# A change to a kernel

A Trainium2 kernel in raw Bass. Each change is traced through the code before it is run; then its result is given, and at the end why.

## The inputs

From the reference program:

~~~python
kernel_name = 'mk_decoder_preln_d4_seqx_r8_9fa614'
~~~

The reference program's inputs, by name, type and shape:

~~~text
x: float32 [8, 100, 128]
ctx_1024: float32 [8, 1444, 128]
L0_attn_Wq: float32 [128, 128]
L0_attn_Wk: float32 [32, 128]
L0_attn_Wv: float32 [32, 128]
L0_attn_Wo: float32 [128, 128]
L0_xattn_Wq: float32 [128, 128]
L0_xattn_Wk: float32 [128, 128]
L0_xattn_Wv: float32 [128, 128]
L0_xattn_gru_wih: float32 [384, 128]
L0_xattn_gru_whh: float32 [384, 128]
L0_xattn_gru_bih: float32 [384]
L0_xattn_gru_bhh: float32 [384]
L0_xattn_slot_norm_w: float32 [128]
L0_xattn_input_norm_w: float32 [128]
L0_ffn_Wg: float32 [8, 128, 128]
L0_ffn_Wu: float32 [8, 128, 128]
L0_ffn_Wd: float32 [8, 128, 128]
L0_ffn_Wr: float32 [128, 8]
L0_ffn_temperature: float32 [1]
L1_attn_w_qkvw: float32 [128, 512]
L1_attn_w_out: float32 [128, 128]
L1_xattn_Wq: float32 [128, 128]
L1_xattn_bq: float32 [128]
L1_xattn_Wk: float32 [128, 128]
L1_xattn_bk: float32 [128]
L1_xattn_Wv: float32 [128, 128]
L1_xattn_bv: float32 [128]
L1_xattn_Wo: float32 [128, 128]
L1_xattn_bo: float32 [128]
L1_ffn_clip_x: float32 [1]
L1_ffn_clip_down: float32 [1]
L1_ffn_w_gate: float32 [352, 128]
L1_ffn_w_up: float32 [352, 128]
L1_ffn_w_down: float32 [128, 352]
L2_attn_w_fc: float32 [128, 128]
L2_attn_w_proj: float32 [128, 128]
L2_attn_ln_g: float32 [128]
L2_attn_ln_b: float32 [128]
L2_xattn_Wk: float32 [128, 128]
L2_xattn_Wq: float32 [128, 128]
L2_xattn_Wv: float32 [128, 128]
L2_ffn_gate_weight: float32 [8, 128]
L2_ffn_ln_gamma: float32 [128]
L2_ffn_ln_beta: float32 [128]
L2_ffn_wi: float32 [8, 128, 512]
L2_ffn_wo: float32 [8, 512, 128]
L2_ffn_conf_w1: float32 [64, 128]
L2_ffn_conf_b1: float32 [64]
L2_ffn_conf_w2: float32 [1, 64]
L2_ffn_conf_b2: float32 [1]
L2_ffn_comp_w: float32 [1, 128]
L2_ffn_comp_b: float32 [1]
L3_attn_Wk: float32 [64, 128]
L3_attn_bk: float32 [64]
L3_attn_Wv: float32 [128, 128]
L3_attn_bv: float32 [128]
L3_attn_Wq: float32 [64, 128]
L3_attn_bq: float32 [64]
L3_attn_gamma: float32 [128]
L3_attn_beta: float32 [128]
L3_xattn_Wq: float32 [128, 128]
L3_xattn_Wk: float32 [128, 32]
L3_xattn_Wv: float32 [128, 32]
L3_xattn_Wo: float32 [128, 128]
L3_ffn_w1: float32 [512, 128]
L3_ffn_b1: float32 [512]
L3_ffn_w2: float32 [128, 512]
L3_ffn_b2: float32 [128]
~~~

## The kernel

This version passes the check below. Parts that the changes do not touch are left out, as marked.

~~~python
from contextlib import ExitStack
import concourse.bass as bass
from concourse import mybir
ALU = mybir.AluOpType
ACT = mybir.ActivationFunctionType
F32 = mybir.dt.float32
BF16 = mybir.dt.bfloat16
AX = mybir.AxisListType
B, T, D = 8, 100, 128
TOK = B * T
HALF = TOK // 2
HB = B // 2
# ... lines 13 to 25 left out
        self.eng, self.sem, self.n = eng, sem, 0
# ... lines 27 to 41 left out
    def sb(self, name, shape, dt=F32):
        return self.ctx.enter_context(self.nc.sbuf_tensor(f"{self.name}_{name}", shape, dt))
    def sem(self, name):
        if self.next == self.first + self.HALF_SEMS:
            raise ValueError(f"{self.name} has more semaphores than half of the stages' range")
        self.next += 1
        return self.ctx.enter_context(self.nc.semaphore(f"{self.name}_{name}", num=self.next - 1))
    def ps(self, name, shape, dt=F32):
        return self.ctx.enter_context(self.nc.psum_tensor(f"{self.name}_{name}", shape, dt))
def ln_sems(s, name="ln"):
    q = Names()
    q.var, q.root, q.norm = s.sem(name + "_var"), s.sem(name + "_root"), s.sem(name + "_norm")
    q.xT, q.xTs = s.sem(name + "_xT_in_psum"), s.sem(name + "_xT_in_sbuf")
    return q
def row_stats(nc, chain, m, rows, read_next=False):
    for b in rows:
        last = nc.vector.bn_stats(m.stats[:, b, :], m.X[:, b, :])
    chain.then(last)
    for b in rows:
        last = nc.vector.bn_aggr(m.mv[:, b, :], m.stats[:, b, :])
# ... lines 62 to 86 left out
    m.table_uses += 1
    nc.scalar.activation(m.spare[0:1, m.table_uses - 1:m.table_uses], m.ones[0:1, 0:1], func)
def ln_root(nc, act, m, q, n, then=None):
    act.wait_ge(q.var, 1)
# ... lines 91 to 99 stand in the diff
def ln_scalar(nc, act, m, q, banks, affine=None):
    for h in range(2):
        act.wait_ge(q.xT, HB * (h + 1))
        dst = m.XNT[:, h * HALF:(h + 1) * HALF]
        if affine is None:
            nc.scalar.copy(dst, banks[h][:, 0:HALF]).then_inc(q.xTs, 1)
        else:
            nc.scalar.activation(dst, banks[h][:, 0:HALF], ACT.Identity, bias=affine[1][:, 0:1],
                                 scale=affine[0][:, 0:1]).then_inc(q.xTs, 1)
NH, HD = 16, 8
NJ = 4
NG = NH // NJ
# ... lines 112 to 121 left out
KB = 3
# ... lines 123 to 148 left out
def attention_long(nc, m, name, wo, out):
# ... lines 150 to 163 left out
    with ExitStack() as ctx:
# ... lines 165 to 195 left out
        pM = s.ps("pM", [128, 3, 512])
        pS = s.ps("pS", [128, 3, 512])
        pO = s.ps("pO", [128, 512])
        pP = s.ps("pP", [128, 512])
        dch, gch = s.sem("vector_own"), s.sem("gpsimd_own")
        s_sel, s_rs = s.sem("selectors"), s.sem("remainder_tables")
        s_q, s_q1, s_qx, s_q2, s_q3 = [s.sem("queries_" + x) for x in ("psum", "term1", "rest", "term2", "term3")]
        s_qd, s_qs, s_qr = s.sem("query_terms_in_dram"), s.sem("query_rows"), s.sem("query_remainders")
        s_ks = s.sem("key_rows")
        s_fill, s_read = s.sem("job_psum"), s.sem("job_read")
        s_m, s_mr, s_nm, s_mx, s_add = [s.sem(x) for x in ("scores_for_max", "max_taken", "maxima", "maxima_split",
# ... lines 207 to 260 left out
        with nc.Block() as block:
            @block.sync
            def _(sp):
                def key_rows_back(b):
                    if b > KB:
                        sp.wait_ge(s_ks, 32 * (b - KB))
                    sp.wait_ge(s_s, 4 * NKT * (b - KB + 1))
# ... lines 268 to 276 left out
                def query_rows(b):
# ... lines 278 to 280 left out
                    if b >= 1:
                        sp.wait_ge(s_qs, 32 * b)
                    for a in range(2):
                        sp.dma_start(QS[64 * a:64 * a + MAXROW, b].rearrange("r i (g t) -> r (i g) t", g=NG),
                                     qd[i][:, :, a, :, x * T:(x + 1) * T].rearrange("k d i t -> (k d) i t"))\
                          .then_inc(s_qs, 16)
# ... lines 287 to 301 left out
                for h in range(2):
                    sp.wait_ge(s_done, h + 1)
                    rows = slice(h * HB, (h + 1) * HB)
                    sp.dma_start(out[rows].rearrange("b t d -> t b d"), m.X[:, rows, :]).then_inc(m.stored, 16)
                sp.wait_ge(m.stored, 32)
            @block.gpsimd
            def _(pool):
                chain = Chain(pool, gch)
                def remainders(b):
                    pool.wait_ge(s_qs, 32 * (b + 1))
# ... lines 312 to 355 left out
            def _(dve):
# ... lines 357 to 372 left out
                def maximum(n):
# ... lines 374 to 376 left out
                    if o // 2 in (REM_AT, REM_AT + 1):
                        k = o - 2 * REM_AT
                        nc.vector.tensor_reduce(NRP[:, b % 2, k:k + 1], v[0:64], AX.X, ALU.max, negate=True)\
                          .then_inc(s_mr, 1)
                    else:
                        p, i = (0, o // 2) if o < 2 * REM_AT else (1, o // 2 - REM_AT - 2)
                        a = 1 - o % 2
                        nc.vector.tensor_reduce(NMP[:, p, i // NC4, a, i % NC4:i % NC4 + 1], v, AX.X, ALU.max,
                                                negate=True).then_inc(s_mr, 1)
                def combine(u):
                    b, p = u // 2, u % 2
                    dve.wait_ge(s_mr, 2 * (PER * b + (REM_AT + 2 if p == 0 else PER)))
# ... lines 389 to 413 left out
                def block_rows(i):
                    rows = (range(B - 1), [B - 1])[i]
# ... lines 416 to 477 left out
            def _(act):
                ln_root(nc, act, m, q, 1, ACT.Exp)
                for i, (a, e) in enumerate(PARTS):
                    act.wait_ge(q.xT, (1, HB, B)[i])
                    nc.scalar.copy(m.XNT[:, a:e], pM[:, i, 0:e - a]).then_inc(q.xTs, 1)
                    act.wait_ge(s_q, i + 1)
                    nc.scalar.copy(QT[:, 0, a:e], pS[:, i, 0:e - a]).then_inc(s_q1, 1)
# ... lines 485 to 487 left out
                for p in range(2):
                    for r in range(4):
                        j, rows, first = 2 * p + r % 2, slice(32 * r, 32 * r + 32), 32 * r + 16 * p
# ... lines 491 to 506 left out
                def gelu(n):
# ... lines 508 to 513 left out
                    nc.scalar.activation(H[:, n % 2, :], pH[n % 2][:, 0:HALF], ACT.Gelu,
                                         bias=w["f3b1"][:, i:i + 1], scale=al[:, i:i + 1]).then_inc(s_g, 1)
                def exps(u, k):
                    for a in range(2):
# ... lines 518 to 523 left out
                        nc.scalar.activation(E[0:r, n % EB, :], score_bank(n)[0:r, 0:NG * T], ACT.Exp,
                                             scale=SCALE8).then_inc(s_e, 1)
                def out_copied(b):
# ... lines 527 to 529 left out
                    nc.scalar.copy(OC[:, :], pO[:, 0:NG * T]).then_inc(s_oc, 1)
                def maxima(u):
# ... lines 532 to 534 left out
                    nc.scalar.copy(NB[:, u % 2, :], pP[:, 0:NG * T]).then_inc(s_read, 1)
                def outT(b):
# ... lines 537 to 539 left out
                    nc.scalar.copy(OT[:, :], pP[:, 144:144 + T]).then_inc(s_read, 1)
# ... lines 541 to 564 left out
            def _(pe):
# ... lines 566 to 568 left out
                for i, (a, e) in enumerate(PARTS):
# ... lines 570 to 573 left out
                    pe.wait_ge(q.xTs, i + 1)
                    nc.tensor.matmul(pS[:, i, 0:e - a], wqp[:, :, :, :, :].rearrange("r d a i g -> r (d a i g)"),
                                     m.XNT[:, a:e], start=True, stop=True).then_inc(s_q, 1)
                def max_scores(n):
                    b, o = n // (2 * PER), n % (2 * PER)
                    if o == 0:
                        if b >= KB:
                            pe.wait_ge(s_ks, 32 * (b - KB + 1))
                        pe.wait_ge(s_qs, 32 * (b + 1))
                    if n >= 3:
                        pe.wait_ge(s_mr, n - 2)
# ... lines 585 to 608 left out
                def score(u, k, a):
# ... lines 610 to 615 left out
                    elif n >= 3:
                        pe.wait_ge(s_mr, 2 * DRAIN)
# ... lines 618 to 648 left out
                def turn(b):
                    fill(("TURN", b))
                    nc.tensor.transpose(pP[:, 144:144 + T], ON[:, :], m.ident[0:T, 0:T]).then_inc(s_fill, 1)
# ... lines 652 to 663 left out
                def turn_rows(i):
                    if i == 0:
                        pe.wait_ge(s_mr, 2 * DRAIN)
# ... lines 667 to 669 left out
                    for b in range(a, e):
                        pe.wait_ge(s_bn, b + 1)
                        c = b % HB * T
                        nc.tensor.transpose(pM[:, 0, c:c + T], m.XN[:, b, :], m.ident[0:T, 0:T]).then_inc(s_bt, 1)
# ... lines 674 to 743 left out
def attention_short(nc, m, name, wq, wk, wv, wo, spare, keys="self", bias=None, beside=None):
    causal = keys == "causal"
    VH = NH if causal else NJ
    KD = VH * HD
    EB = 4
    N = 2 * B
    with ExitStack() as ctx:
        s = Stage(nc, ctx, name)
        q = ln_sems(s)
        wT = s.sb("wT", [128, 4, 128])
# ... lines 754 to 762 left out
        QB = spare[:, 0:NG * TOK].rearrange("p (g t) -> p g t", g=NG)
        KB = spare[:, NG * TOK:2 * NG * TOK].rearrange("p (g t) -> p g t", g=NG)
        at = 2 * NG * TOK
        QN = spare[:, at:at + TOK]
        at += TOK
        if beside is None:
            KN = spare[:, at:at + TOK]
            at += TOK
            V = spare[0:T, at:at + B * VH * 32].rearrange("p (b h d) -> p b h d", b=B, h=VH)
        else:
            KN = m.XNT
# ... lines 774 to 776 left out
        BY_SCALAR = 6
        EARLY = len(EARLY_AT)
        ROOTS = N + 3
# ... lines 780 to 785 stand in the diff
        pS = s.ps("pS", [128, 2, 512])
        pO = s.ps("pO", [128, 2, 512])
        pX = s.ps("pX", [128, 512])
        pP = s.ps("pP", [128, 512])
        early_bank = [pO[:, 1, :], pP, pO[:, 0, :], pS[:, 0, :], pO[:, 1, :], pP, pO[:, 0, :], pS[:, 1, :], pS[:, 0, :]]
        bank_free_behind = [None, None, None, None, 0, 1, 2, None, 3]
        out_bank = [pP] * (B - 1) + [pM[:, 0, :]]
# ... lines 793 to 804 left out
        s_wT, s_w = s.sem("weights_transposed"), s.sem("weights_ready")
        s_cx, s_cxs = s.sem("context_turned"), s.sem("context_turned_sbuf")
        s_z, s_bg, s_bo, s_table = s.sem("buffers_cleared"), s.sem("masked_biases"), s.sem("bias_added"), s.sem("tables")
        s_q, s_k, s_v = s.sem("queries_psum"), s.sem("keys_psum"), s.sem("values_psum")
        s_qs, s_ks, s_vs = s.sem("queries_sbuf"), s.sem("keys_sbuf"), s.sem("values_sbuf")
        s_m, s_mr, s_mx = s.sem("scores_for_max"), s.sem("max_taken"), s.sem("maxima_split")
        s_nt, s_nb = s.sem("maxima_turned"), s.sem("maxima_sbuf")
        s_s, s_e, s_pv = s.sem("scores"), s.sem("exps"), s.sem("weighted")
        s_oc, s_tt, s_on = s.sem("out_sbuf"), s.sem("out_token_major"), s.sem("out_normalised")
# ... lines 814 to 828 stand in the diff
                if beside is not None:
                    beside[0](sp, m)
            @block.gpsimd
            def _(pool):
# ... lines 833 to 838 stand in the diff
                    pool.wait_ge(q.norm, B)
                for b in range(0, B, 2):
                    nc.gpsimd.memset(V[:, b:b + 2], 0.0)
                nc.gpsimd.memset(MXP[:], 0.0).then_inc(s_z, 1)
                if causal:
                    for b in range(B):
                        last = nc.gpsimd.tensor_tensor(m.X[:, b, :], m.X[:, b, :], bias[3][:, :], ALU.add)
# ... lines 846 to 865 left out
                if causal:
# ... lines 867 to 873 left out
            def _(dve):
                chain = Chain(dve, dch)
                def weights():
                    dve.wait_ge(s_wT, 4)
                    v = pX[:, :].rearrange("p (n c) -> p n c", n=4)
                    if causal:
                        nc.vector.tensor_copy(wT[:, :, :], v).then_inc(s_w, 1)
                        nc.vector.tensor_copy(mask16[:, 0, :], m.mask[:, 0, :])
                    else:
                        nc.vector.tensor_copy(wT[:, 0, :], v[:, 0, :])
                        nc.vector.tensor_copy(wT[:, 1, :].rearrange("p (j g d) -> p j g d", j=NJ, g=NG),
                                              v[:, 1, 0:KD].rearrange("p (j d) -> p j d", j=NJ).unsqueeze(2)
                                              .broadcast_to((128, NJ, NG, HD)))
                        nc.vector.tensor_copy(wT[:, 2, 0:KD], v[:, 2, 0:KD])
                        nc.vector.tensor_copy(wT[:, 3, :], v[:, 3, :]).then_inc(s_w, 1)
                ln_vector(nc, dve, chain, m, q, fresh=not causal, gap=weights)
                def query(h, i):
                    if i == 0:
                        dve.wait_ge(s_q, h + 1)
                    c = slice(h * HALF, (h + 1) * HALF)
                    src = pS[:, h, 0:HALF]
                    if i == 0 and causal:
                        nc.vector.tensor_scalar(QN[:, c], src, bias[0][:, 0:1], None, ALU.add).then_inc(s_qs, 1)
                    elif i == 0:
                        nc.vector.tensor_copy(QN[:, c], src).then_inc(s_qs, 1)
                    elif causal:
                        nc.vector.tensor_scalar(QB[:, i - 1, c], src, bias[0][:, 0:1], m.gmask[:, i - 1:i],
                                                ALU.add, ALU.mult).then_inc(s_qs, 1)
# ... lines 902 to 907 stand in the diff
                    dve.wait_ge(s_v, 1)
                    if causal:
                        for i in range(2):
                            last = nc.vector.tensor_tensor(
                                V[:, HB * i:HB * (i + 1), :, 0:HD],
                                pO[0:T, i, :].rearrange("t (b h d) -> t b h d", b=HB, d=HD),
                                bias[2][:, :].rearrange("t (h d) -> t h d", d=HD).unsqueeze(1)
                                .broadcast_to((T, HB, NH, HD)), ALU.add)
                    else:
                        last = nc.vector.tensor_copy(V[:, :, :, 0:HD], pO[0:T, 0, 0:B * KD]
                                                     .rearrange("t (b j d) -> t b j d", b=B, d=HD))
                    last.then_inc(s_vs, 1)
                def maximum(u):
# ... lines 921 to 927 stand in the diff
                        dve.wait_ge(s_nt, b - 1)
                    dve.wait_ge(s_mr, 2 * (b + 1))
                    term = MXP[:, b % 2, :, :].rearrange("t g (j c) -> t j g c", c=32)
# ... lines 931 to 935 left out
                def out_copied(b):
# ... lines 937 to 939 left out
                    nc.vector.tensor_copy(OC[:, b % 2, :], pO[:, b % 2, 0:NG * T]).then_inc(s_oc, 1)
                def normalised(b):
# ... lines 942 to 945 left out
                    nc.vector.tensor_tensor(ON[:, :].rearrange("t (h d) -> t h d", d=HD),
                                            out_bank[b][0:T, 0:D].rearrange("t (h d) -> t h d", d=HD),
                                            rden[:, :].unsqueeze(2).broadcast_to((T, NH, HD)),
# ... lines 949 to 962 left out
                def query_weights():
                    dve.wait_ge(s_w2, 1)
                    nc.vector.tensor_scalar(m.Mqk[:, :], pX[:, 0:D], gw["x0sw"][:, 0:1], float(D) ** -0.5,
                                            ALU.mult, ALU.mult).then_inc(s_wr, 1)
                def gru_copy(i):
                    dve.wait_ge(s_wt, i + 1)
                    nc.vector.tensor_copy((m.wihT, m.whhT)[i][:, :], (pX, pS[:, 1, :])[i][:, 0:3 * D])\
                      .then_inc(s_wc, 1)
                def gate_weights():
                    dve.wait_ge(s_w3, 1)
                    nc.vector.tensor_scalar(m.gate_w[:, :], pX[:, 0:3 * D], gw["x0iw"][:, 0:1], None, ALU.mult)
# ... lines 974 to 981 left out
                def context_roots():
# ... lines 983 to 985 left out
                    chain.then(nc.vector.scalar_tensor_tensor(out=m.ctx_r[:, :, :], in0=rc[:, :, :], scalar=0.5,
                                                              in1=m.ctx_r[:, :, :], op0=ALU.mult, op1=ALU.add))
                    nc.vector.tensor_tensor(m.ctx_tm[:, :, 0:KT_FULL, D], ss[:, :, 0:KT_FULL],
# ... lines 989 to 994 stand in the diff
                    for b in range(B):
                        if t == at(b, PROJ_AT):
                            residual(b)
                    if t < N:
# ... lines 999 to 1006 stand in the diff
                        if t == at(b, PV_AT):
                            out_copied(b)
                        if t == at(b, TM_AT):
# ... lines 1010 to 1032 left out
            def _(act):
                ln_root(nc, act, m, q, 1, ACT.Exp)
                if causal:
                    for h in range(2):
                        act.wait_ge(s_cx, h + 1)
# ... lines 1038 to 1062 stand in the diff
                        b = CONTEXT_ORDER[n]
                        if k == 0:
                            act.wait_ge(m.ctx_loaded[b], 32)
                            if n >= 1:
                                act.wait_ge(s_sq, n)
                        ins = nc.scalar.activation(junk[:, k, :], m.ctx_tm[:, b, k, 0:D], ACT.Square,
                                                   scale=float(D) ** -0.5, accum_out=ss[:, b, k:k + 1])
# ... lines 1070 to 1078 left out
                def maxima(b):
# ... lines 1080 to 1082 left out
                    nc.scalar.copy(NB[:, b % 2, :], pX[:, 0:NG * T]).then_inc(s_nb, 1)
                def exps(u):
# ... lines 1085 to 1087 left out
                    nc.scalar.activation(E[:, u % EB, :, :], pS[0:T, :, 0:NG * T], ACT.Exp,
                                         scale=SCALE8).then_inc(s_e, 1)
# ... lines 1090 to 1114 left out
            def _(pe):
                pe.wait_ge(m.loaded[name], m.load_total[name])
                for n in range(4):
                    nc.tensor.transpose(pX[:, n * 128:n * 128 + rows[n]], srcs[n][0:rows[n], :],
                                        m.ident[0:rows[n], 0:rows[n]]).then_inc(s_wT, 1)
                if causal:
                    for b in range(B):
                        pe.wait_ge(m.ctx_loaded[b], 32)
                        last = nc.tensor.transpose(pO[:, b // HB, (b % HB) * T:(b % HB + 1) * T],
# ... lines 1124 to 1179 stand in the diff
                        last = nc.tensor.matmul(pX[:, g * T:(g + 1) * T], MXP[:, b % 2, g, :], m.ident16[0:T, 0:T],
                                                start=(g == 0), stop=True, skip_group_check=True)
                    last.then_inc(s_nt, 1)
# ... lines 1183 to 1190 stand in the diff
                    if p == 0:
                        pe.wait_ge(s_nb, b + 1)
                    if u >= 1:
                        pe.wait_ge(s_e, u)
                    for a in range(2):
                        j = 2 * p + a
                        nc.tensor.matmul(pS[0:T, a, 0:NG * T], group_rows(KN, j)[:, tokens(b)],
                                         group_rows(QB, j)[:, :, tokens(b)], start=True, stop=False,
                                         skip_group_check=True)
                    for a in range(2):
                        j = 2 * p + a
                        nc.tensor.matmul(pS[0:T, a, 0:NG * T], group_rows(m.ones16, j)[:, 0:T],
                                         group_rows(NB, j)[:, b % 2, :], start=False, stop=True,
                                         skip_group_check=True).then_inc(s_s, 1)
                def weigh(b):
# ... lines 1206 to 1211 stand in the diff
                        for j in range(NJ):
                            e = E[:, (2 * b + j // 2) % EB, j % 2, :]
                            out = pO[32 * j:32 * j + 32, b % 2, 0:NG * T]
                            if causal:
# ... lines 1216 to 1221 left out
                            if g == NG - 1 or not causal:
                                ins.then_inc(s_pv, 1)
                def token_major(b):
                    pe.wait_ge(s_oc, b + 1)
                    if b == B - 1:
                        pe.wait_ge(s_mr, N)
                    elif b >= 1:
# ... lines 1229 to 1241 left out
                def early_context(i):
                    if i % 3 == 0:
                        pe.wait_ge(m.ctx_loaded[B - 3 + i // 3], 32)
                    if i == 1:
                        pe.wait_ge(s_ks, 2 * NQ)
                    elif i == 2:
                        pe.wait_ge(s_vs, 1)
                    elif i == 3:
                        pe.wait_ge(s_qs, NQ)
                    elif i == 7:
                        pe.wait_ge(s_qs, 2 * NQ)
# ... lines 1253 to 1258 left out
                def query_product():
                    pe.wait_ge(s_nb, B)
                    pe.wait_ge(m.loaded["L0x"], m.load_total["L0x"])
                    nc.tensor.matmul(pX[:, 0:D], gw["x0q"][:, :], gw["x0k"][:, :], start=True, stop=True)\
                      .then_inc(s_w2, 1)
                def gru_turned(i):
# ... lines 1265 to 1268 left out
                    for c in range(3):
                        last = nc.tensor.transpose((pX, pS[:, 1, :])[i][:, c * D:(c + 1) * D],
                                                   gw[("x0ih", "x0hh")[i]][:, c, :], m.ident[:, :])
                    last.then_inc(s_wt, 1)
                def gate_product():
                    pe.wait_ge(s_wr, 1)
                    pe.wait_ge(s_wc, 1)
                    nc.tensor.matmul(pX[:, 0:3 * D], gw["x0v"][:, :], m.wihT[:, :], start=True, stop=True)\
                      .then_inc(s_w3, 1)
                for t in range(LAST + 1):
                    for b in range(B):
                        if t == at(b, PROJ_AT):
# ... lines 1281 to 1286 stand in the diff
                        if t == 2 * b + NT_AT:
                            turn_maxima(b)
                    for b in range(B):
# ... lines 1290 to 1310 left out
    src = m.a["ctx_1024"]
# ... lines 1312 to 1314 left out
def slot_attention(nc, m):
# ... lines 1316 to 1320 left out
    SB = 5
# ... lines 1322 to 1328 left out
    with ExitStack() as ctx:
# ... lines 1330 to 1343 left out
        U = s.sb("U", [T, D])
# ... lines 1345 to 1347 left out
        pS = s.ps("pS", [128, SB, 512])
# ... lines 1349 to 1351 left out
        banks = {"U": pU, "G": pG, **{f"S{i}": pS[:, i, :] for i in range(SB)}}
# ... lines 1353 to 1357 left out
        s_q, s_qs = s.sem("q_psum"), s.sem("q_sbuf")
# ... lines 1359 to 1367 left out
        with nc.Block() as block:
# ... lines 1369 to 1530 left out
            def _(act):
# ... lines 1532 to 1537 left out
                def queries(n):
                    act.wait_ge(s_q, n + 1)
                    if n >= 2:
                        act.wait_ge(s_s, 3 * (n - 1))
                    nc.scalar.activation(QS[:, n % 2, :], pT[:, QT:QT + T], ACT.Copy,
                                         scale=w["x0iw"][:, 0:1]).then_inc(s_qs, 1)
                def exps(n, c):
# ... lines 1545 to 1547 left out
                    for k in range(4 * c, 4 * c + 4):
                        last = nc.scalar.activation(E[:, n % 3, k, :], E[:, n % 3, k, :], ACT.Exp,
                                                    scale=m.ctx_r[:, n % B, k:k + 1],
# ... lines 1551 to 1609 left out
            def _(pe):
# ... lines 1611 to 1627 left out
                def slots_turned(n):
                    pe.wait_ge(s_sn, n + 1)
                    if n >= 1:
                        pe.wait_ge(s_qs, n)
                    nc.tensor.transpose(pT[:, 0:T], m.XN[:, n % B, :], m.ident[0:T, 0:T])
                    nc.tensor.transpose(pT[:, T:2 * T], SN[:, n % 2, :], m.ident[0:T, 0:T]).then_inc(s_t, 1)
                def query(n):
                    pe.wait_ge(s_ts, n + 1)
                    nc.tensor.matmul(pT[:, QT:QT + T], Mqk[:, :], STs[:, n % 4, 1, :],
                                     start=True, stop=True).then_inc(s_q, 1)
                def scores(n):
                    pe.wait_ge(s_qs, n + 1)
# ... lines 1640 to 1727 left out
def mixture_golden(nc, m):
# ... lines 1729 to 1732 left out
    with ExitStack() as ctx:
# ... lines 1734 to 1750 left out
        with nc.Block() as block:
# ... lines 1752 to 1833 left out
            def _(act):
# ... lines 1835 to 1838 left out
                nc.scalar.activation(inh[:, :, :], pW[0:T, 0:B * NE].rearrange("p (b e) -> p b e", e=NE),
                                     ACT.Exp, scale=itemp[:, 0:1]).then_inc(s_ex, 1)
# ... lines 1841 to 1846 left out
                nc.scalar.activation(wz[:, :, :], dist[:, :, :], ACT.Exp, scale=-10.0).then_inc(s_fw, 1)
                nc.scalar.activation(fb[:, :, :], dist[:, :, :], ACT.Exp, scale=-1.0 / 0.3).then_inc(s_fw, 1)
# ... lines 1849 to 1852 left out
            def _(pe):
# ... lines 1854 to 1857 left out
                for b in range(B):
                    pe.wait_ge(q.xTs, 1 + b // HB)
# ... lines 1860 to 1888 left out
def attention_regrouped(nc, m):
# ... lines 1890 to 1895 left out
    with ExitStack() as ctx:
# ... lines 1897 to 1919 left out
        s_q, s_qs = s.sem("qkvw_psum"), s.sem("qkvw_sbuf")
        s_d = [s.sem("q_k_in_dram"), s.sem("v_w_in_dram")]
        s_l = [s.sem("q_k_regrouped"), s.sem("v_w_regrouped")]
        s_k, s_v = s.sem("k_heads_innermost"), s.sem("v_heads_innermost")
# ... lines 1924 to 1933 left out
        def rows(ap):
# ... lines 1935 to 1944 left out
        with nc.Block() as block:
            @block.sync
            def _(sp):
                def write(p, b):
                    sp.wait_ge(s_qs, B * p + b + 1)
# ... lines 1950 to 1972 left out
            def _(pool):
                for n in range(N):
                    pool.wait_ge(s_e, n + 1)
                    pool.wait_ge(s_v, 1 if n == 0 else 2)
# ... lines 1977 to 1981 left out
            def _(dve):
# ... lines 1983 to 1985 left out
                def products(n):
                    dve.wait_ge(s_k, 1 if n == 0 else 2)
# ... lines 1988 to 2011 left out
                def weighted(n):
                    dve.wait_ge(s_e, n + 1)
                    dve.wait_ge(s_v, 1 if n == 0 else 2)
# ... lines 2015 to 2055 left out
            def _(act):
                ln_root(nc, act, m, q, 1, ACT.Exp)
                ln_scalar(nc, act, m, q, [pT[:, 0, :], pT[:, 1, :]])
                for n in range(2 * B):
                    act.wait_ge(s_q, n + 1)
                    nc.scalar.copy(QK[:, n // B, n % B, :], pQ[0:T, n % 4, 0:256]).then_inc(s_qs, 1)
# ... lines 2062 to 2069 left out
                for n in range(N):
# ... lines 2071 to 2078 left out
                    nc.scalar.activation(E[:, n % 2, :], src, ACT.Exp, scale=2.0 ** -0.5).then_inc(s_e, 1)
# ... lines 2080 to 2087 left out
                for h in range(2):
                    act.wait_ge(s_t, h + 1)
                    nc.scalar.copy(m.XNT[:, h * HALF:(h + 1) * HALF], pT[:, h, 0:HALF]).then_inc(s_ts, 1)
                load_table(nc, m, ACT.Sqrt)
            @block.tensor
            def _(pe):
                ln_tensor(nc, pe, m, q, [pT[:, 0, :], pT[:, 1, :]])
                pe.wait_ge(m.loaded[name], m.load_total[name])
                pe.wait_ge(q.xTs, 2)
                for n in range(2 * B):
                    p, b = n // B, n % B
                    if n >= 4:
                        pe.wait_ge(s_qs, n - 3)
# ... lines 2101 to 2141 left out
def attention_wide(nc, m):
# ... lines 2143 to 2146 left out
    with ExitStack() as ctx:
# ... lines 2148 to 2157 left out
        U = s.sb("U", [T, D])
        UT = s.sb("UT", [128, T])
        pS = s.ps("pS", [128, 4, 512])
        pE = s.ps("pE", [128, 2, 512])
        pY = s.ps("pY", [128, 512])
        pO = s.ps("pO", [128, 512])
        vch = s.sem("vector_own")
        s_w, s_ws = s.sem("weights_psum"), s.sem("weights_ready")
        s_q, s_qs = s.sem("q_psum"), s.sem("q_sbuf")
# ... lines 2167 to 2319 left out
    for i, sem, dst in ((1, q2.norm, m.XN2 if dst2 is None else dst2), (0, q.norm, m.XN)):
# ... lines 2321 to 2331 left out
def attention_fixed_keys(nc, m):
# ... lines 2333 to 2336 left out
    with ExitStack() as ctx:
# ... lines 2338 to 2346 left out
        pS = s.ps("pS", [128, 4, 512])
# ... lines 2348 to 2443 left out
def mixture_top1(nc, m):
# ... lines 2445 to 2451 left out
    with ExitStack() as ctx:
# ... lines 2453 to 2466 left out
        G = s.sb("G", [T, B, D])
# ... lines 2468 to 2496 left out
        with nc.Block() as block:
# ... lines 2498 to 2601 left out
            def _(act):
# ... lines 2603 to 2632 left out
                def affine(e):
# ... lines 2634 to 2636 left out
                    nc.scalar.activation(XT[:, e % 2, :], pC[:, e % 2, 0:CAPACITY], ACT.Identity,
                                         bias=w["f2b"][:, 0:1], scale=w["f2g"][:, 0:1]).then_inc(s_xt, 1)
# ... lines 2639 to 2748 left out
def attention_delta_rule(nc, m):
# ... lines 2750 to 2752 left out
    with ExitStack() as ctx:
# ... lines 2754 to 2763 left out
        bias = s.sb("bias", [T, D])
# ... lines 2765 to 2768 left out
        U = s.sb("U", [T, 2, HB, D])
# ... lines 2770 to 2775 left out
        s_kq, s_kqs, s_v, s_vs = s.sem("k_q_psum"), s.sem("k_q_sbuf"), s.sem("v_psum"), s.sem("v_sbuf")
        s_kk, s_l = s.sem("k_k_and_k_q"), s.sem("masked")
        s_kc, s_lt = s.sem("k_k_sbuf"), s.sem("levels_masked")
        s_one, s_ks = s.sem("key_ones"), s.sem("key_rows")
# ... lines 2780 to 2787 left out
        with nc.Block() as block:
# ... lines 2789 to 2842 left out
            def _(act):
# ... lines 2844 to 2859 left out
                for h in range(2):
                    cols = slice(h * HALF, (h + 1) * HALF)
                    act.wait_ge(s_kq, 2 * h + 1)
                    nc.scalar.activation(KT[:, cols], pA[0:DS, h, 0:HALF], ACT.Identity,
                                         bias=w["a3bk"][:, 0:1]).then_inc(s_kqs, 1)
                    act.wait_ge(s_kq, 2 * h + 2)
                    nc.scalar.activation(QT[:, cols], pB[0:DS, h, 0:HALF], ACT.Identity,
                                         bias=w["a3bq"][:, 0:1]).then_inc(s_kqs, 1)
# ... lines 2868 to 2958 left out
def ffn_quantised(nc, m):
# ... lines 2960 to 2965 left out
    with ExitStack() as ctx:
        s = Stage(nc, ctx, name)
        q = ln_sems(s)
        ident16 = s.sb("ident16", [128, 128], BF16)
# ... lines 2970 to 3002 left out
        src = [(w["f1g"], i) for i in range(3)] + [(w["f1u"], i) for i in range(3)]
        def tile(buf, k):
            return buf[0:ROWS[k % 3], k, :]
        with nc.Block() as block:
# ... lines 3007 to 3107 left out
            def _(act):
# ... lines 3109 to 3111 left out
                def context_copied(i):
                    act.wait_ge(s_ct, i + 1)
                    bank, dst = group(i)
# ... lines 3115 to 3122 left out
                for n in range(N):
# ... lines 3124 to 3127 left out
                    nc.scalar.activation(SG[0:r, n % 2, :], pG[0:r, n % 2, 0:HALF], ACT.Silu,
                                         scale=sg[0:r, k:k + 1]).then_inc(s_si, 1)
# ... lines 3130 to 3133 left out
            def _(pe):
# ... lines 3135 to 3139 left out
                def context_turned(i):
                    bank, _ = group(i)
# ... lines 3142 to 3223 left out
        def sb(name, shape, dt=F32):
            return ctx.enter_context(nc.sbuf_tensor(name, shape, dt))
        def sem(name):
            return ctx.enter_context(nc.semaphore(name))
# ... lines 3228 to 3230 left out
        m.XNT = sb("XNT", [128, TOK])
# ... lines 3232 to 3244 left out
        m.before = sb("before", [T, T])
        m.below = sb("below", [128, 8, 128])
        m.sel = sb("sel", [8, 8, 128])
        m.ident16 = sb("ident16", [128, 128], BF16)
        m.ones16 = sb("ones16", [128, 128], BF16)
        m.gmask = sb("gmask", [128, NG])
# ... lines 3251 to 3257 left out
        def want(stage, key, shape, src, slot=None, part=None):
# ... lines 3259 to 3353 left out
    for key, src in (("q", "Wq"), ("k", "Wk"), ("v", "Wv"), ("o", "Wo")):
# ... lines 3355 to 3361 left out
    for key, src in (("f1g", "w_gate"), ("f1u", "w_up")):
# ... lines 3363 to 3387 left out
    for key, src, f in (("q", "Wq", 128), ("k", "Wk", 32), ("v", "Wv", 32), ("o", "Wo", 128)):
# ... lines 3389 to 3445 left out
    for stage, dst, src in m.loads:
        if stage != "L0a":
            sp.dma_start(dst, src).then_inc(m.loaded[stage], 16)
def other_tables(nc, pool, m, s_set):
# ... lines 3450 to 3454 left out
        last = nc.gpsimd.memset(m.order[:, :, e], float(NE - e))
# ... lines 3456 to 3469 left out
    for i, sz in [(0, 1)] + [(k + 1, v) for k, v in enumerate(LEVELS)]:
        blocks = 128 // (2 * sz)
        cols = slice(0, sz) if i == 0 else slice(sz, 2 * sz)
        lo = sz if i == 0 else 0
# ... lines 3474 to 3501 left out
~~~

## The check

Each version is built for the chip and then run in the instruction-level simulator with its race detector on. The run must end, and the outputs must be finite and agree with the reference within bounds. A version can fail by a data race, a semaphore race, a deadlock, NaN or inf, wrong values, a read of memory that it has not written, or a refusal by the build. The simulator fills memory that was never written with NaN and refuses most reads of bytes that still belong to an earlier tile.

## Change 1, to the kernel above

~~~diff
--- before.py
+++ after.py
@@ -91,9 +91,9 @@
     nc.scalar.activation(m.root[:, 0:n, :], m.veps[:, 0:n, :], ACT.Sqrt).then_inc(q.root, 1)
     if then is not None:
         load_table(nc, m, then)
-def ln_tensor(nc, pe, m, q, banks, src=None):
+def ln_tensor(nc, pe, m, q, banks, src=None, rows=range(B)):
     src = m.XN if src is None else src
-    for b in range(B):
+    for b in rows:
         pe.wait_ge(q.norm, b + 1)
         nc.tensor.transpose(banks[b // HB][:, (b % HB) * T:(b % HB + 1) * T], src[:, b, :],
                             m.ident[0:T, 0:T]).then_inc(q.xT, 1)
@@ -780,6 +780,7 @@
         if causal:
             CX = s.sb("CX", [128, TOK])
             bg = s.sb("bg", [128, NG])
+            bgq = s.sb("bgq", [128, NG])
             mask16 = m.XN2[:, :, :].rearrange("t b d -> t (b d)").bitcast(BF16)[:, 0:2 * NG * T]\
                 .rearrange("t (i k) -> t i k", i=2)
         pM = s.ps("pM", [128, 2, 512])
@@ -814,15 +815,26 @@
         s_ot, s_ots = s.sem("outT_psum"), s.sem("outT_sbuf")
         s_y, s_x = s.sem("y_psum"), s.sem("residual_added")
         s_kept = s.sem("later_keys_cleared") if causal else s_e
+        if causal:
+            s_kv, s_qa = s.sem("keys_by_vector"), s.sem("queries_by_scalar")
         rows = [128, KD, KD, 128] if not causal else [128] * 4
         srcs = [wq, wk, wv, wo]
         NQ = NG + 1
+        BY_ACT = 2 if causal else NG
         S_AT, NT_AT, PV_AT, TM_AT, TURN_AT, PROJ_AT = 5, 3, 8, 9, 10, 11
         LAST = 2 * (B - 1) + PROJ_AT - 1
         def at(b, tick):
             return 2 * b + tick - (1 if b == B - 1 else 0)
         def group_rows(ap, j):
             return ap[32 * j:32 * j + 32]
+        def in_out_banks(u):
+            return causal and u in (2, 4, 6)
+        def max_banks(u):
+            return pO if in_out_banks(u) else pM
+        def reader_before(u):
+            if in_out_banks(u):
+                return u - 1
+            return u - 1 if causal and 3 <= u <= 7 else u
         with nc.Block() as block:
             @block.sync
             def _(sp):
@@ -833,6 +845,8 @@
                 if causal:
                     pool.wait_ge(m.loaded[name], m.load_total[name])
                     nc.gpsimd.tensor_tensor(bg[:, :], m.gmask[:, :], bias[1][:, 0:1].broadcast_to((128, NG)),
+                                            ALU.mult)
+                    nc.gpsimd.tensor_tensor(bgq[:, :], m.gmask[:, :], bias[0][:, 0:1].broadcast_to((128, NG)),
                                             ALU.mult).then_inc(s_bg, 1)
                     for b in range(B):
                         pool.wait_ge(m.ctx_loaded[b], 32)
@@ -902,6 +916,12 @@
                     else:
                         nc.vector.tensor_scalar(QB[:, i - 1, c], src, m.gmask[:, i - 1:i], None,
                                                 ALU.mult).then_inc(s_qs, 1)
+                def keys_by_vector():
+                    dve.wait_ge(s_bg, 1)
+                    dve.wait_ge(s_k, 1)
+                    for g in range(BY_ACT, NG):
+                        nc.vector.tensor_scalar(KB[:, g, 0:HALF], pX[:, 0:HALF], m.gmask[:, g:g + 1], bg[:, g:g + 1],
+                                                ALU.mult, ALU.add).then_inc(s_kv, 1)
                 def values():
                     dve.wait_ge(s_z, 1)
                     nc.vector.memset(V[:, :, :, HD], 1.0)
@@ -921,7 +941,7 @@
                     b, p = u // 2, u % 2
                     dve.wait_ge(s_m, 2 * (u + 1))
                     nc.vector.tensor_reduce(nm[:, b % 2, 2 * p:2 * p + 2, :],
-                                            pM[0:T, :, 0:NG * T].rearrange("t a (g k) -> t a g k", k=T),
+                                            max_banks(u)[0:T, :, 0:NG * T].rearrange("t a (g k) -> t a g k", k=T),
                                             AX.X, ALU.max, negate=True).then_inc(s_mr, 1)
                 def split(b):
                     if b >= 2:
@@ -989,6 +1009,8 @@
                                             m.ctx_r[:, :, 0:KT_FULL], ALU.mult)
                     nc.vector.tensor_tensor(m.ctx_tm[0:TAIL, :, KT_FULL, D], ss[0:TAIL, :, KT_FULL],
                                             m.ctx_r[0:TAIL, :, KT_FULL], ALU.mult)
+                if causal:
+                    keys_by_vector()
                 for i in range(NQ):
                     query(0, i)
                 for t in range(LAST + 1):
@@ -999,8 +1021,9 @@
                         maximum(t)
                     if t == 0:
                         values()
-                        for i in range(NQ):
-                            query(1, i)
+                        if not causal:
+                            for i in range(NQ):
+                                query(1, i)
                     for b in range(B):
                         if t == 2 * b + 1:
                             split(b)
@@ -1038,25 +1061,37 @@
                         nc.scalar.copy(CX[:, h * HALF:(h + 1) * HALF], pO[:, h, 0:HALF]).then_inc(s_cxs, 1)
                     act.wait_ge(s_bg, 1)
                     act.wait_ge(m.loaded[name], m.load_total[name])
-                ln_scalar(nc, act, m, q, [pS[:, 0, :], pS[:, 1, :]])
+                else:
+                    ln_scalar(nc, act, m, q, [pS[:, 0, :], pS[:, 1, :]])
                 def key(h):
                     act.wait_ge(s_k, h + 1)
                     c = slice(h * HALF, (h + 1) * HALF)
                     src = (pX if h == 0 else pP)[:, 0:HALF]
-                    for g in range(NG):
+                    for g in range(BY_ACT if h == 0 else NG):
                         if causal:
                             nc.scalar.activation(KB[:, g, c], src, ACT.Identity, bias=bg[:, g:g + 1],
                                                  scale=m.gmask[:, g:g + 1]).then_inc(s_ks, 1)
                         else:
                             nc.scalar.activation(KB[:, g, c], src, ACT.Copy,
                                                  scale=m.gmask[:, g:g + 1]).then_inc(s_ks, 1)
+                    if causal and h == 0:
+                        ln_scalar(nc, act, m, q, [pS[:, 0, :], pS[:, 1, :]])
                     if causal:
                         nc.scalar.activation(KN[:, c], src, ACT.Identity, bias=bias[1][:, 0:1]).then_inc(s_ks, 1)
                     else:
                         act.wait_ge(s_v, 1)
                         nc.scalar.copy(KN[:, c], src).then_inc(s_ks, 1)
+                def later_queries():
+                    act.wait_ge(s_q, 2)
+                    c, src = slice(HALF, TOK), pS[:, 1, 0:HALF]
+                    nc.scalar.activation(QN[:, c], src, ACT.Identity, bias=bias[0][:, 0:1]).then_inc(s_qa, 1)
+                    for g in range(NG):
+                        nc.scalar.activation(QB[:, g, c], src, ACT.Identity, bias=bgq[:, g:g + 1],
+                                             scale=m.gmask[:, g:g + 1]).then_inc(s_qa, 1)
                 key(0)
                 key(1)
+                if causal:
+                    later_queries()
                 def squares(lo, hi):
                     for i in range(lo, min(hi, B * NKT)):
                         n, k = divmod(i, NKT)
@@ -1124,56 +1159,72 @@
                                                    m.ctx_tm[0:T, b, 0, 0:D], m.ident[0:T, 0:T])
                         if b % HB == HB - 1:
                             last.then_inc(s_cx, 1)
-                ln_tensor(nc, pe, m, q, [pS[:, 0, :], pS[:, 1, :]])
-                pe.wait_ge(s_w, 1)
+                def key_product(h):
+                    if causal:
+                        pe.wait_ge(s_cxs, h + 1)
+                    else:
+                        pe.wait_ge(q.xTs, h + 1)
+                    nc.tensor.matmul((pX, pP)[h][:, 0:HALF], wT[:, 1, :],
+                                     (CX if causal else m.XNT)[:, h * HALF:(h + 1) * HALF],
+                                     start=True, stop=True).then_inc(s_k, 1)
+                def query_product_of(h):
+                    pe.wait_ge(q.xTs, h + 1)
+                    nc.tensor.matmul(pS[:, h, 0:HALF], wT[:, 0, :], m.XNT[:, h * HALF:(h + 1) * HALF],
+                                     start=True, stop=True).then_inc(s_q, 1)
+                def value_products():
+                    for b in range(B):
+                        src = (CX if causal else m.XNT)[:, b * T:(b + 1) * T]
+                        out = pO[0:T, b // HB, (b % HB) * D:(b % HB + 1) * D] if causal \
+                            else pO[0:T, 0, b * KD:(b + 1) * KD]
+                        last = nc.tensor.matmul(out, src, wT[:, 2, 0:KD], start=True, stop=True)
+                    last.then_inc(s_v, 1)
                 if causal:
-                    pe.wait_ge(s_cxs, 2)
-                    nc.tensor.matmul(pX[:, 0:HALF], wT[:, 1, :], CX[:, 0:HALF], start=True, stop=True)\
-                      .then_inc(s_k, 1)
-                    nc.tensor.matmul(pP[:, 0:HALF], wT[:, 1, :], CX[:, HALF:TOK], start=True, stop=True)\
-                      .then_inc(s_k, 1)
-                pe.wait_ge(q.xTs, 1)
-                nc.tensor.matmul(pS[:, 0, 0:HALF], wT[:, 0, :], m.XNT[:, 0:HALF], start=True, stop=True)\
-                  .then_inc(s_q, 1)
-                if not causal:
-                    nc.tensor.matmul(pX[:, 0:HALF], wT[:, 1, :], m.XNT[:, 0:HALF], start=True, stop=True)\
-                      .then_inc(s_k, 1)
-                pe.wait_ge(q.xTs, 2)
-                if not causal:
-                    nc.tensor.matmul(pP[:, 0:HALF], wT[:, 1, :], m.XNT[:, HALF:TOK], start=True, stop=True)\
-                      .then_inc(s_k, 1)
-                nc.tensor.matmul(pS[:, 1, 0:HALF], wT[:, 0, :], m.XNT[:, HALF:TOK], start=True, stop=True)\
-                  .then_inc(s_q, 1)
-                for b in range(B):
-                    src = (CX if causal else m.XNT)[:, b * T:(b + 1) * T]
-                    out = pO[0:T, b // HB, (b % HB) * D:(b % HB + 1) * D] if causal else pO[0:T, 0, b * KD:(b + 1) * KD]
-                    last = nc.tensor.matmul(out, src, wT[:, 2, 0:KD], start=True, stop=True)
-                last.then_inc(s_v, 1)
+                    pe.wait_ge(s_w, 1)
+                    key_product(0)
+                    ln_tensor(nc, pe, m, q, [pS[:, 0, :], pS[:, 1, :]])
+                    query_product_of(0)
+                    key_product(1)
+                else:
+                    ln_tensor(nc, pe, m, q, [pS[:, 0, :], pS[:, 1, :]])
+                    pe.wait_ge(s_w, 1)
+                    query_product_of(0)
+                    key_product(0)
+                    key_product(1)
+                    query_product_of(1)
+                    value_products()
                 def tokens(b):
                     return slice(b * T, (b + 1) * T)
                 def max_scores(u):
                     b, p = u // 2, u % 2
+                    bank = max_banks(u)
                     if u == 0:
-                        pe.wait_ge(s_ks, NG)
+                        pe.wait_ge(s_ks, BY_ACT)
+                        if causal:
+                            pe.wait_ge(s_kv, NG - BY_ACT)
                         pe.wait_ge(s_qs, 1)
                     elif u == 2 * HB:
-                        pe.wait_ge(s_ks, NQ + NG)
-                        pe.wait_ge(s_qs, NQ + 1)
+                        pe.wait_ge(s_ks, BY_ACT + 1 + NG)
+                        if causal:
+                            pe.wait_ge(s_qa, 1)
+                        else:
+                            pe.wait_ge(s_qs, NQ + 1)
+                    if u == 2 and causal:
+                        pe.wait_ge(s_vs, 1)
                     if u >= 1:
-                        pe.wait_ge(s_mr, u)
+                        pe.wait_ge(s_mr, reader_before(u))
                     if causal:
                         for a in range(2):
-                            nc.tensor.matmul(pM[0:T, a, 0:NG * T], m.ident16[0:T, 0:T], mask16[:, 0, :],
+                            nc.tensor.matmul(bank[0:T, a, 0:NG * T], m.ident16[0:T, 0:T], mask16[:, 0, :],
                                              start=True, stop=False, skip_group_check=True)
                     for a in range(2):
                         j = 2 * p + a
-                        nc.tensor.matmul(pM[0:T, a, 0:NG * T], group_rows(QN, j)[:, tokens(b)],
+                        nc.tensor.matmul(bank[0:T, a, 0:NG * T], group_rows(QN, j)[:, tokens(b)],
                                          group_rows(KB, j)[:, :, tokens(b)], start=not causal, stop=True,
                                          skip_group_check=True).then_inc(s_m, 1)
                 def turn_maxima(b):
                     pe.wait_ge(s_mx, b + 1)
                     if b == 0:
-                        pe.wait_ge(s_ks, NQ)
+                        pe.wait_ge(s_ks, BY_ACT + 1)
                     else:
                         pe.wait_ge(s_nb, b)
                     for g in range(NG):
@@ -1183,8 +1234,10 @@
                 def score(u):
                     b, p = u // 2, u % 2
                     if u == 0:
-                        pe.wait_ge(s_qs, 2 * NQ)
-                        pe.wait_ge(s_ks, 2 * NQ)
+                        pe.wait_ge(s_qs, NQ if causal else 2 * NQ)
+                        if causal:
+                            pe.wait_ge(s_qa, NQ)
+                        pe.wait_ge(s_ks, BY_ACT + NG + 2)
                         if beside is not None:
                             pe.wait_ge(s_ca, BY_SCALAR)
                             pe.wait_ge(s_cv, EARLY - BY_SCALAR)
@@ -1206,6 +1259,8 @@
                     pe.wait_ge(s_kept, 2 * (b + 1))
                     if b == 0:
                         pe.wait_ge(s_vs, 1)
+                        if causal:
+                            pe.wait_ge(s_mr, 7)
                     if b >= 2:
                         pe.wait_ge(s_oc, b - 1)
                     for g in range(NG if causal else 1):
@@ -1281,6 +1336,10 @@
                             project(b)
                     if t < N:
                         max_scores(t)
+                    if causal and t == 0:
+                        value_products()
+                    if causal and t == 1:
+                        query_product_of(1)
                     if 0 <= t - S_AT < N:
                         score(t - S_AT)
                     for b in range(B):
~~~

### Trace

1. Hunks in order.
 - `ln_tensor` gains `rows`, default `range(B)`.
 - New SBUF `bgq` [128, NG], 16 bytes per partition.
 - New semaphores `s_kv`, `s_qa` (causal only); `BY_ACT`; helpers `in_out_banks`, `max_banks`, `reader_before`.
 - GpSimd computes `bgq`, and `s_bg` moves to that instruction.
 - Vector gains `keys_by_vector`: reads pX, writes KB groups 2 and 3 of the first half.
 - `maximum` reads pM or pO.
 - `keys_by_vector()` is placed before `query(0, i)`; `query(1, i)` becomes non-causal only.
 - Scalar: causal `ln_scalar` moves inside `key(0)`; `later_queries` reads pS bank 1 and writes QN, QB.
 - Tensor: products are split into functions; value products move to t=0 and the second query product to t=1. Wait counts change in `max_scores`, `turn_maxima`, `score` and `weigh`.

2. Non-causal path. BY_ACT = NG = 4. The product order is query 0, key 0, key 1, query 1, values, with `q.xTs` waits of 1 and then 2, as before. The counts are `BY_ACT + 1 + NG` = 9 = NQ + NG, and `BY_ACT + NG + 2` = 10 = 2·NQ. `reader_before(u)` returns u. The else branch still runs `ln_scalar`. This path is equivalent.

3. Does a causal call with `beside` exist? `early_context` waits `s_ks` for 2·NQ = 10, while causal `s_ks` now ends at 2+1+4+1 = 8. With `beside`, KN is m.XNT, and only the non-causal arm protects it (`act.wait_ge(s_v, 1)` before the KN copy). The causal arm had no such guard even before the change, so those waits appear to belong to the non-causal call. The call itself is left out.

4. New operands. Both `tensor_tensor` results come from GpSimd on SBUF. `bias[0]` is behind `m.loaded[name]`. `s_bg` fires with the second instruction; each Q7 core does its share of the first before its share of the second, so `bg` is complete too. Vector waits `s_bg` 1 before it reads `bg`; Scalar waits it before `bg` and `bgq`. Vector reads PSUM and writes SBUF, which is legal. Two more semaphores count against `HALF_SEMS`; its value is left out.

5. Start-up cycle? Tensor turns weights into pX and context into pO, then waits `s_w` 1. Vector supplies that from the `weights` gap, which needs only `s_wT` 4. `key_product(0)` waits `s_cxs` 1; Scalar gives it after `ln_root` (`q.var` comes from Vector) and `s_cx` 1. Then `ln_tensor` needs `q.norm`, which needs the root that Scalar has already done. Scalar runs `key(0)` groups 0 and 1 at `s_k` 1, then `ln_scalar` on `q.xT` 4 and 8. `query_product_of(0)` takes `q.xTs` 1 and `key_product(1)` takes `s_cxs` 2. Vector's `query(0, 0)` takes `s_q` 1. No cycle is found.

6. Who overwrites pX and pS? `key_product(0)` overwrites pX after `s_w`, when the weight copy is complete. `query_product_of(0)` writes pS bank 0 after `q.xTs` 1 while Scalar may read bank 1, a separate bank. Bank 1 is rewritten after `q.xTs` 2. These hold.

7. Ticks 0 and 1. `max_scores(0)` waits `s_ks` 2, `s_kv` 2 and `s_qs` 1, so all four KB groups and the first half of QN are written. `value_products` writes pO after context copies at `s_cxs` 2. Vector runs maximum(0), then `values` on `s_v`. At t=1 `max_scores(1)` waits `s_mr` 1, then query product 1 raises `s_q` to 2. Scalar has passed `key(1)` on `s_k` 2 and can start `later_queries`. It all moves.

8. Do the alternating maximum banks lose a reader?
 - u=2: pO, after `s_vs` 1, `s_mr` 1.
 - u=3: pM, last used by u=1, `s_mr` 2 covers it.
 - u=4: pO after u=2, `s_mr` 3.
 - u=5: `s_mr` 4 covers u=3.
 - u=6: `s_mr` 5 covers u=4.
 - u=7: `s_mr` 6 covers u=5.
 - u=8: `s_mr` 8 covers u=7, and so on to 15.
 
 `weigh(0)` at t=8 waits `s_mr` 7, so the u=6 read of pO has ended. Each bank has its last reader counted.

9. Later halves. u=8 waits `s_ks` 7 = 2+1+4, which is all KB groups of half 1, and `s_qa` 1 for QN. `score(0)` waits `s_qs` 5, `s_qa` 5 and `s_ks` 8, freeing both pS banks and pP and covering QB. `turn_maxima(0)` overwrites pX after `s_ks` 3, Scalar's KN read; Vector's reads were covered by `s_kv` 2 at u=0. The counts agree.

10. KB lies in `spare` and Scalar now writes it before `q.norm` 8, which it formerly followed through `q.xT`. GpSimd still waits `q.norm` before clearing V, though its later add to `m.X` gives that wait a reason of its own. What `spare` aliases is left out, so this stays open.

11. Are the readers of pX kept apart? Vector does `dve.wait_ge(s_bg, 1)`, `dve.wait_ge(s_k, 1)`, then twice `tensor_scalar(KB[:, g, 0:HALF], pX[:, 0:HALF], ...)`. Scalar does `act.wait_ge(s_k, h + 1)` = 1, two activations from the same `pX[:, 0:HALF]`, then `ln_scalar`, then the KN activation, again from pX. `s_kv` is waited only by Tensor, and `s_ks` is not waited by Vector here. All four quadrants of one bank are read by both engines.

12. Could an indirect order close it? `keys_by_vector` follows `ln_vector`, which finishes `q.norm`. That needs the root, which Scalar issued before `key(0)`, so it says nothing of groups 0 and 1. The KN read follows `q.xT` 8, hence `q.norm` 8: Vector's reads start right after the same norm, with no edge between them. Two 400-column Vector reads take about (400+150)/0.96 ≈ 570 ns each. Scalar does two 400-column copies of about 520 ns each after the last transposes and then reads pX, so overlap is close. If Vector is late, nothing holds Scalar's KN read back either.

13. The Trainium skill's PSUM page says two engines on one bank × quadrant at once raise PSUM_COLLISION, Scalar read with Vector read included, and the readers get wrong data. The earlier code had Scalar alone read pX for keys, so the conflict is new. Both only read, so a detector that looks for conflicting writes alone would miss it.

14. Weighing: counts, banks and dependencies otherwise close, with two left-out matters (`spare`, semaphore budget). The fault met first is the unordered Scalar and Vector reading of pX, a PSUM bank conflict. The forecast is a race report, with doubt over whether read against read is flagged.

Verdict before the run: it fails with a data race (chance of passing: 42 in 100).

### Result

The version failed with a data race.

~~~text
PsumBankConflict: PSUM bank conflict (core 0): Activation READ(L1x_pX) and the earlier DVE READ(L1x_pX) both use PSUM bank 6, partitions 0-31, and nothing orders them: the earlier instruction is DVE instruction #879 and engine Activation is only synchronized with DVE instructions through #865.
Prior Instruction I-5393 : DVE TensorScalarPtr out=[dt.float32@CT_set+5600:[[12288, 128], [1, 400]]] in=[dt.float32@L1x_pX_set:[[512, 128], [1, 400]], dt.float32@gmask_set+3:[[4, 128], [1, 1]], dt.float32@L1x_bg_set+3:[[4, 128], [1, 1]]] op0=AluOpType.mult reverse0=False op1=AluOpType.add reverse1=False apply_transpose=False is_tensor_scalar_addr=False is_scalar_tensor_tensor=False is_tensor_tensor_scan=False negate_second_output=False  update:S[L1x_keys_by_vector]++1
Current Instruction I-5629 : ACT Activation wait:S[L1x_keys_psum]>=1 out=[dt.float32@CT_set+3200:[[12288, 128], [1, 400]]] in=[dt.float32@L1x_pX_set:[[512, 128], [1, 400]], dt.float32@L1x_bg_set:[[4, 128], [1, 1]], dt.float32@gmask_set:[[4, 128], [1, 1]], 0] func=ActivationFunctionType.Identity  update:S[L1x_keys_sbuf]++1
~~~

## Trying a fix

Steps 11 and 12 found it: the DVE entry writes offset 5600, which is 3200 + 3 · 800, group 3; the Activation entry writes 3200, group 0 of `key(0)`. Both wait only for the key product. One Scalar wait on `s_kv`, before its first read of pX, orders every pair.

~~~diff
--- before.py
+++ after.py
@@ -1068,4 +1068,6 @@
                     c = slice(h * HALF, (h + 1) * HALF)
                     src = (pX if h == 0 else pP)[:, 0:HALF]
+                    if causal and h == 0:
+                        act.wait_ge(s_kv, NG - BY_ACT)
                     for g in range(BY_ACT if h == 0 else NG):
                         if causal:
~~~

Vector raises `s_kv` to 2 after both its reads, so Scalar's two group reads and its KN read all follow them. Vector needs only the root, `s_bg` and `s_k` 1, none of which waits for `key(0)`, so no cycle should form. The wait also puts Scalar's KB writes behind the norms again, as they were before the change. No count changes. A second fault in the alternating banks or in left-out lines remains possible. Chance of passing: 84 in 100.

The patched version passed the check.

The pass bears out the missing order and cures it; the patched version was not run on a chip. Scalar's groups 0 and 1 and `ln_scalar` no longer start before Vector's norms and two key reads end; `ln_scalar` reads `pS`, so the bank rule did not ask that of it. Neither "only" holds: Vector also waits `dve.wait_ge(s_bg, 1)` for its key reads, and the `weights` gap needs `dve.wait_ge(s_wT, 4)`. The rest of `ln_vector` is left out, so "Vector needs only the root" partly guesses.

## Why change 1 failed

The deciding rule is in both the message and the Trainium skill's PSUM page: two engines on one bank and quadrant conflict, even read against read. The original kernel was protected because Scalar alone read the key product in `pX`.

A chip can be harmed: the page measured overlapping Scalar and Vector reads as PSUM_COLLISION, with mostly wrong data for the readers. Which of Scalar's reads would overlap on a chip was not run.

The trace in hindsight. The forecast was right, by the real cause. Steps 11 and 12 decided it. Step 12 has one false phrase: "Scalar does two 400-column copies of about 520 ns each after the last transposes". `ln_scalar` waits `q.xT` 4 and then 8, so only the second copy must follow the last transpose. The times recount: 550/0.96 ≈ 573 ns and 186 + 333 ≈ 519 ns. The counts of steps 8 and 9 hold, 7 and 8 of `s_ks` included. Step 13's doubt is settled: the checker does report read against read. Steps 3, 4 and 10 rested on left-out lines (the call, `HALF_SEMS`, what `spare` aliases). The pass shows that the patched version builds with both new semaphores; it does not settle step 10 for the failing version, since the patch puts Scalar's KB writes behind the norms again.

To carry over. When a change lets Scalar and Vector both read the same quadrants of one PSUM bank, look for waits that order the one read after the other, directly or through other engines; a shared wait on the producing matmul does not order read against read.
